# A change to a kernel

A Trainium2 kernel in raw Bass. Each change is traced through the code before it is run; then its result is given, and at the end why.

## The inputs

The reference program's inputs, by name, type and shape:

~~~text
x: float32 [32, 256, 256]
cond_1024: float32 [32, 256]
ctx_1024: float32 [32, 256, 256]
L0_xcond_W_mod: float32 [256, 1536]
L0_xcond_b_mod: float32 [1536]
L0_xcond_W_qkv: float32 [256, 768]
L0_xcond_b_qkv: float32 [768]
L0_xcond_W_proj: float32 [256, 256]
L0_xcond_b_proj: float32 [256]
L0_xcond_W_qc: float32 [256, 256]
L0_xcond_b_qc: float32 [256]
L0_xcond_W_kvc: float32 [256, 512]
L0_xcond_b_kvc: float32 [512]
L0_xcond_W_cproj: float32 [256, 256]
L0_xcond_b_cproj: float32 [256]
L0_xcond_W_mlp1: float32 [256, 1024]
L0_xcond_b_mlp1: float32 [1024]
L0_xcond_W_mlp2: float32 [1024, 256]
L0_xcond_b_mlp2: float32 [256]
~~~

## The kernel

This version passes the check below. Parts that the changes do not touch are left out, as marked.

~~~python
from contextlib import ExitStack
import concourse.bass as bass
from concourse import mybir
F32 = mybir.dt.float32
F16 = mybir.dt.float16
ALU = mybir.AluOpType
ACT = mybir.ActivationFunctionType
AX_X = mybir.AxisListType.X
P = 128
LN_EPS = 1e-6
TILES = 16
SHIFT_UNIT = 64.0
PLAN = {
    "max_self": (0, 0, 0), "exp_self": (0, 1, 6), "max_cross": (2, 1, 0), "exp_cross": (3, 0, 6),
    "load_x": (-2, 1, 13), "ln1": (-1, 0, 0), "norm1": (-1, 0, 6), "t1": (-1, 0, 8), "t1_hi": (-1, 0, 9),
    "t1_lo": (-1, 0, 10), "q": (-1, 0, 14), "q_hi": (-1, 0, 15), "q_lo": (-1, 0, 15), "stack_q": (-1, 1, 5),
    "k": (-1, 1, 2), "k_hi": (-1, 1, 2), "k_lo": (-1, 1, 6), "stack_k": (-1, 1, 6), "v": (-1, 1, 11),
    "v_hi": (-1, 1, 11), "split_self": (0, 0, 15), "m_self": (0, 1, 1), "m_copy_self": (0, 1, 2),
    "o_gather_self": (1, 0, 11), "o_recip_self": (1, 0, 12), "r_out_self": (1, 0, 15), "r_back_self": (1, 1, 1),
    "o_norm_self": (1, 1, 1), "o_hi_self": (1, 1, 3), "o_lo_self": (1, 1, 4), "rows_a": (0, 1, 1),
    "xr": (0, 1, 13), "proj": (1, 1, 6), "x2": (1, 1, 9), "x2_add": (1, 1, 12), "ln2": (1, 1, 13),
    "norm2": (2, 0, 1), "t2": (2, 0, 2), "t2_hi": (2, 0, 2), "t2_lo": (2, 0, 3), "qc": (2, 0, 5),
# ... lines 23 to 35 left out
BANK = {
# ... lines 37 to 39 left out
AHEAD = {
# ... lines 41 to 61 left out
PE_ORDER = ("m_self", "m_cross", "qc", "cproj", "tc", "kc", "t3", "mlp1_0", "mlp1_1", "mlp1_2", "mlp1_3", "vc", "t1",
            "proj", "mlp2", "q", "k", "v", "t2")
AV_AFTER = 6
class Batch:
    def __init__(self, n):
        self.n, self.pair, self.u = n, n // 2, n % 2
def moment(step, n):
    lag, half, slot = PLAN[step]
    return ((n + lag) * 2 + half) * TILES + slot - AHEAD.get(n, {}).get(step, 0)
# ... lines 71 to 86 left out
        def predecessors(turns):
            turns = [t[1:] for t in sorted(turns)]
            return dict(zip(turns[1:], turns))
# ... lines 90 to 93 left out
        for bank in set(BANK.values()):
# ... lines 95 to 98 left out
        self.last = max(max(at for _, at in self.steps), max(self.av))
def block_kernel(nc, x, cond, ctx_in, W_mod, b_mod, W_qkv, b_qkv, W_proj, b_proj, W_qc, b_qc, W_kvc, b_kvc,
                 W_cproj, b_cproj, W_mlp1, b_mlp1, W_mlp2, b_mlp2, out):
    NB, T, D = x.shape
    F = W_mlp1.shape[1]
    C, FC = D // P, F // P
    NH = 16
    HD = D // NH
    assert (NB, T, D, HD, C, FC) == (32, 256, 256, 16, 2, 8)
    PAIRS = NH // 2
    KINDS = ("self", "cross")
    line = Timeline(NB, KINDS)
    def slots(at, late_setup, last_setup=None):
        for slot in range(line.first, line.last + 1):
            if slot == 0:
                late_setup()
            if slot == 2 * TILES and last_setup:
                last_setup()
            at(slot, lambda step: line.steps.get((step, slot)))
    with ExitStack() as stack:
        def sb(name, shape, dt=F32):
            return stack.enter_context(nc.sbuf_tensor(name, shape, dt))
        def psum(name, banks):
            return stack.enter_context(nc.psum_tensor(name, [P, banks, 512], F32))
        def sem(name):
            return stack.enter_context(nc.semaphore(name))
        def sems(name):
            return [sem(f"{name}_{u}") for u in range(2)]
        max_ps, exp_ps, o_ps, dense_ps = psum("max_ps", 2), psum("exp_ps", 2), psum("o_ps", 1), psum("dense_ps", 3)
# ... lines 128 to 141 left out
        X = sb("X", [P, 2, 2, D])
        Ctx = sb("Ctx", [P, 2, D])
        XR = sb("XR", [P, 2, D])
        X2 = sb("X2", [P, 2, 2, D])
        XC = sb("XC", [P, 2, 2, D])
        X3 = sb("X3", [P, 2, D])
        Y = sb("Y", [P, 2, D])
        LN = ("1", "2", "c", "3")
# ... lines 150 to 157 left out
        rows_b = sb("rows_b", [P, 2, 2, D])
# ... lines 159 to 161 left out
        V = {k: sb(f"V_{k}", [P, 2, 2, NH, 2 * HD]) for k in KINDS}
# ... lines 163 to 167 left out
        o_sb = {k: sb(f"o_sb_{k}", [P, 2, C * T]) for k in KINDS}
        o_n = {k: sb(f"o_n_{k}", [P, C, T]) for k in KINDS}
        o_d = {k: sb(f"o_d_{k}", [P, 32]) for k in KINDS}
        o_r = {k: sb(f"o_r_{k}", [P, 32]) for k in KINDS}
        o_rb = {k: sb(f"o_rb_{k}", [P, C, T]) for k in KINDS}
        ot = {k: sb(f"ot_{k}", [P, 2, C, T], F16) for k in KINDS}
        G = sb("G", [P, FC, T])
        g_split = sb("g_split", [P, 2, FC, T], F16)
        def dram(name, shape, dt=F32):
            return nc.dram_tensor(name, shape, dt, kind="Internal").ap()
# ... lines 178 to 180 left out
        ready = {n: sem(f"ready_{n}") for n in BANK}
        taken = {n: sem(f"taken_{n}") for n in BANK}
        max_ready = {k: sem(f"max_ready_{k}") for k in KINDS}
        max_taken = {k: sem(f"max_taken_{k}") for k in KINDS}
# ... lines 185 to 188 left out
        o_copied = {k: sem(f"o_copied_{k}") for k in KINDS}
        o_recip = {k: sem(f"o_recip_{k}") for k in KINDS}
        o_mult = {k: sem(f"o_mult_{k}") for k in KINDS}
        ot_hi, ot_lo = ({k: sem(f"{n}_{k}") for k in KINDS} for n in ("ot_hi", "ot_lo"))
        stats_done, mv_done = ({k: sem(f"{n}_{k}") for k in LN} for n in ("stats", "mv"))
        norm_step = {k: sem(f"norm_step_{k}") for k in LN}
        hi_done = {n: sem(f"hi_{n}") for n in ("t1", "t2", "tc", "t3", "q", "k", "qc", "kc")}
        g_hi, g_lo = sem("g_hi"), sem("g_lo")
        xr_done, xc_done, xm_done = sem("xr_done"), sem("xc_done"), sem("xm_done")
        x2_done, y_done = sem("x2_done"), sem("y_done")
        x_in, c_in, stored = sems("x_in"), sems("c_in"), sems("stored")
        rows_a_in, rows_b_in = sems("rows_a_in"), sems("rows_b_in")
        stacked = {n: sems(f"stacked_{n}") for n in split}
        mrow_in = {k: sems(f"mrow_{k}") for k in KINDS}
        o_n_in, o_d_in, r_out, o_rb_in = (
            {k: sems(f"{n}_{k}") for k in KINDS} for n in ("o_n_in", "o_d_in", "r_out", "o_rb_in"))
        bias_in = sem("bias_in")
        setup_in, w_in = sem("setup_in"), [sem(f"w_in_{i}") for i in range(4)]
        w_hi_done, w_lo_done, late_in = sem("w_hi_done"), sem("w_lo_done"), sem("late_in")
        zeroed, ident_zero, ident_made, consts = sem("zeroed"), sem("ident_zero"), sem("ident_made"), sem("consts")
        pe_set, dve_set, act_set, sp_set = sem("pe_set"), sem("dve_set"), sem("act_set"), sem("sp_set")
        QKV_OF = {"q": "self", "k": "self", "qc": "cross", "kc": "cross"}
        STACK_DMAS = {"q": 6, "k": 6, "qc": 6, "kc": 6}
        PART = 3 * HD
        def dmas(b, n):
            return (b.pair + 1) * (16 * n)
        def wait_dmas_before(eng, pair_of_sems, b, n):
            if b.n == 0:
                return
            eng.wait_ge(pair_of_sems[1 - b.u], dmas(Batch(b.n - 1), n))
        def wait_count(eng, s, value):
            if value > 0:
                eng.wait_ge(s, value)
        def flat(t):
            return t[:].rearrange("p a b -> p (a b)")
# ... lines 224 to 227 left out
        W_ORDER = ("qkv", "mlp1", "kvc", "proj", "qc", "cproj", "mlp2")
        EARLY_W = W_ORDER[:-1]
        w_wait = {"qkv": (0, 16), "mlp1": (1, 16), "kvc": (2, 64), "proj": (2, 64), "qc": (2, 64), "cproj": (2, 64),
                  "mlp2": (3, 16)}
        STACKED_COLS = {"qkv": [(0, HD ** -0.5), (D, 1.0)], "qc": [(0, HD ** -0.5)], "kvc": [(0, 1.0)]}
        PLAIN_COLS = {"qkv": slice(2 * D, 3 * D), "qc": None, "kvc": slice(D, 2 * D)}
        def w_parts(name, w):
            parts = []
            for at, scale in STACKED_COLS.get(name, []):
                src = staged[name][:, :, at:at + D].rearrange("p k (g c a d) -> p k c a d g", g=4, c=C, a=2)
                dst = w[:, :, at:at + D].rearrange("p k (c a d g) -> p k c a d g", c=C, a=2, g=4)
                parts += [(src[:, k, c, a], dst[:, k, c, a], scale) for k in range(C) for c in range(C) for a in range(2)]
            cols = PLAIN_COLS.get(name, slice(0, w_shapes[name][1]))
            if cols is not None:
                parts.append((staged[name][:, :, cols], w[:, :, cols], 1.0))
            return parts
        def stacked_bias(src, at, a, c):
            return bass.AP(tensor=src.tensor, offset=at + 16 * a + 32 * c, ap=[[1, HD], [64, 4], [1, 1]])
        room = q_stack["cross"][:].rearrange("p u a b -> p (u a b)").bitcast(F32)
        MOD = room[0:NB, 0:6 * D]
# ... lines 248 to 264 left out
        def three(eng, dst, a_hi, a_lo, b_hi, b_lo, first=True, last=True):
            eng.matmul(dst, a_hi, b_hi, start=first, stop=False)
            eng.matmul(dst, a_hi, b_lo, start=False, stop=False)
            return eng.matmul(dst, a_lo, b_hi, start=False, stop=last)
# ... lines 269 to 271 left out
        def _(sp):
# ... lines 273 to 283 left out
            def load_weight(name):
                nc.sync.dma_start(staged[name], w_dram[name].rearrange("(k p) n -> p k n", p=P)
                                  ).then_inc(w_in[w_wait[name][0]], 16)
# ... lines 287 to 300 left out
            def late_setup():
                sp.wait_ge(dve_set, 12)
                nc.sync.dma_start(rows_a_dram[:, 0], MOD[:, 2 * D:3 * D]).then_inc(sp_set, 16)
                nc.sync.dma_start(rows_b_dram[:, 0], MOD[:, 5 * D:6 * D]).then_inc(sp_set, 16)
                nc.sync.dma_start(rows_a_dram[:, 1], gb_a).then_inc(sp_set, 16)
                nc.sync.dma_start(rows_b_dram[:, 1], gb_m).then_inc(sp_set, 16)
                nc.sync.dma_start(bc_dram, bc_row[0:1]).then_inc(sp_set, 16)
                sp.wait_ge(sp_set, 16 * 5)
                nc.sync.dma_start(bc_rows[:], bass.AP(tensor=bc_dram.tensor, offset=0, ap=[[0, P], [1, D]])).then_inc(sp_set, 16)
            def sp_wait(s, value):
                if value > 0:
                    sp.wait_ge(s, value)
            def load_x(b):
                sp_wait(xr_done, b.n - 1)
                sp_wait(norm_step["1"], (b.n - 1) * 3)
                nc.sync.dma_start(X[:, b.u], x[b.n:b.n + 1].rearrange("a (t p) d -> p (a t) d", p=P)
                                  ).then_inc(x_in[b.u], 16)
            def load_c(b):
                sp_wait(norm_step["c"], b.n * 3)
                nc.sync.dma_start(Ctx[:], ctx_in[b.n:b.n + 1].rearrange("a (t p) d -> p (a t) d", p=P)
                                  ).then_inc(c_in[b.u], 16)
            def load_rows(b, dst, src, s):
                row = src[b.n:b.n + 1].rearrange("a r d -> a (r d)")
                nc.sync.dma_start(dst[:, b.u].rearrange("p r d -> p (r d)"), row.to_broadcast([P, 2 * D])
                                  ).then_inc(s[b.u], 16)
            def do_stack(b, n):
                kind = QKV_OF[n]
                if kind == "cross" and b.n == 0:
                    sp.wait_ge(consts, 3)
                sp_wait(exp_ready[kind], (b.n - 1) * TILES)
                for sign, parts in ((1, (1, 2) if n[0] == "q" else (0, 1)), (0, (0,) if n[0] == "q" else (2,))):
                    sp_wait(hi_done[n] if sign else taken[n], b.n + 1)
                    stack_of = (q_stack if n[0] == "q" else k_stack)[kind]
                    for part in parts:
                        for ab in range(2):
                            at = 64 * ab + HD * part
                            nc.sync.dma_start(stack_of[at:at + HD, b.u], split[n][64 * ab:64 * ab + 64, sign]
                                              ).then_inc(stacked[n][b.u], 16)
            def mrow(b, kind):
                sp_wait(taken[f"m_{kind}"], b.n + 1)
                for ab in range(2):
                    nc.sync.dma_start(q_stack[kind][64 * ab + PART:64 * ab + PART + 2, b.u],
                                      mt[kind][16 * ab:16 * ab + 16]).then_inc(mrow_in[kind][b.u], 16)
            def o_gather(b, kind):
                sp_wait(o_recip[kind], b.n)
                sp_wait(o_copied[kind], b.n * 4 + 4)
                nc.sync.dma_start(o_d[kind][:], o_sb[kind][1:P:32].rearrange("p g (a e) -> p (g a) e", e=32)
                                  ).then_inc(o_d_in[kind][b.u], 16)
                sp_wait(ot_lo[kind], b.n)
                for g in range(2):
                    nc.sync.dma_start(o_n[kind][64 * g:64 * g + 64], o_sb[kind][0:P:2, g]
                                      ).then_inc(o_n_in[kind][b.u], 16)
            def r_store(b, kind):
                sp_wait(o_recip[kind], b.n + 1)
                flat = r_dram[kind][b.u].rearrange("j g (a e) -> (j g a) e", e=32)
                nc.sync.dma_start(flat, o_r[kind][:]).then_inc(r_out[kind][b.u], 16)
            def r_fetch(b, kind):
                sp_wait(r_out[kind][b.u], dmas(b, 1))
                sp_wait(o_mult[kind], b.n)
                for g in range(2):
                    rows = r_dram[kind][b.u, :, g]
                    (j_step, j_n), (e_step, e_n) = [tuple(v) for v in rows.ap]
                    nc.sync.dma_start(o_rb[kind][64 * g:64 * g + 64],
                                      bass.AP(tensor=rows.tensor, offset=rows.offset,
                                              ap=[[j_step, j_n], [0, HD], [e_step, e_n]])).then_inc(o_rb_in[kind][b.u], 16)
            def store(b):
                sp_wait(y_done, b.n + 1)
                nc.sync.dma_start(out[b.n:b.n + 1].rearrange("a (t p) d -> p (a t) d", p=P), Y[:]
                                  ).then_inc(stored[b.u], 16)
            def at(slot, due):
                if (b := due("load_x")):
                    load_x(b)
                if (b := due("rows_a")):
                    sp_wait(taken["proj"], b.n - 1)
                    load_rows(b, rows_a, rows_a_dram, rows_a_in)
                if (b := due("rows_b")):
                    sp_wait(taken["mlp2"], b.n - 1)
                    load_rows(b, rows_b, rows_b_dram, rows_b_in)
                if (b := due("load_c")):
                    load_c(b)
                for kind in KINDS:
                    if (b := due(f"m_copy_{kind}")):
                        mrow(b, kind)
                for n in split:
                    if (b := due(f"stack_{n}")):
                        do_stack(b, n)
                for kind in KINDS:
                    if (b := due(f"o_gather_{kind}")):
                        o_gather(b, kind)
                    if (b := due(f"r_out_{kind}")):
                        r_store(b, kind)
                    if (b := due(f"r_back_{kind}")):
                        r_fetch(b, kind)
                if (b := due("store")):
                    store(b)
            slots(at, late_setup)
            for u in range(2):
                sp.wait_ge(stored[u], 16 * NB // 2)
        @block.tensor
        def _(pe):
            pe.wait_ge(ident_made, 1)
            pe.wait_ge(dve_set, 1)
            for c in range(C):
                mm = pe.transpose(dense_ps[:, 0, c * NB:(c + 1) * NB], csil[:, c * P:(c + 1) * P], ident[0:NB, 0:NB])
            mm.then_inc(pe_set, 1)
            pe.wait_ge(dve_set, 2)
            for i in range(3):
                dst = (max_ps, max_ps, exp_ps)[i][0:NB, i % 2]
                for c in range(C):
                    mm = pe.matmul(dst, cT[:, c], (wm, wm2)[c][:, i * 512:(i + 1) * 512], start=c == 0, stop=c == C - 1)
            mm.then_inc(pe_set, 1)
            pe.wait_ge(dve_set, 3)
            for i, part in enumerate((0, 1, 3, 4)):
                for c in range(C):
                    mm = pe.transpose(dense_ps[:, 1, (2 * i + c) * NB:(2 * i + c + 1) * NB],
                                      MOD[:, part * D + c * P:part * D + (c + 1) * P], ident[0:NB, 0:NB])
            mm.then_inc(pe_set, 1)
            pe.wait_ge(dve_set, 5)
            pe.wait_ge(w_lo_done, 1)
# ... lines 420 to 453 left out
            def last_setup():
                pe.wait_ge(consts, 2)
            def tenant(b, unit):
                if (prev := line.tenant_before.get((unit, b.n))):
                    pe.wait_ge(taken[prev[0]], prev[1] + 1)
                return dense_ps[:, BANK[unit]]
            def turn(b, unit, k):
                pe.wait_ge(norm_step[k], b.n * 3 + 3)
                ps = tenant(b, unit)
                for c in range(C):
                    for t in range(2):
                        mm = pe.transpose(ps[:, c * T + t * P:c * T + (t + 1) * P], xn[k][:, t, c * P:(c + 1) * P], ident[:])
                mm.then_inc(ready[unit], 1)
            def features_out(b, unit, src, name, col):
                ps = tenant(b, unit)
                for m in range(2):
                    for c in range(C):
                        w = slice(col + m * P, col + (m + 1) * P)
                        mm = three(pe, ps[:, m * T:(m + 1) * T], w_hi[name][:, c, w], w_lo[name][:, c, w],
                                   src[:, 0, c], src[:, 1, c], c == 0, c == C - 1)
                mm.then_inc(ready[unit], 1)
            def tokens_out(b, unit, src, name, col):
                ps = tenant(b, unit)
                for t in range(2):
                    tok = slice(t * P, (t + 1) * P)
                    for c in range(C):
                        mm = three(pe, ps[:, t * D:(t + 1) * D], src[:, 0, c, tok], src[:, 1, c, tok],
                                   w_hi[name][:, c, col:col + D], w_lo[name][:, c, col:col + D], c == 0, c == C - 1)
                mm.then_inc(ready[unit], 1)
            def turn_maxima(b, kind):
                pe.wait_ge(mh_step[kind], b.n * 2 + 2)
                ps = tenant(b, f"m_{kind}")
                for qt in range(2):
                    mm = pe.transpose(ps[:, 0:P].bitcast(F16)[:, qt * P:(qt + 1) * P],
                                      mh_wide[kind][:, 32 * qt:32 * qt + P], ident16[:])
                mm.then_inc(ready[f"m_{kind}"], 1)
            def mlp2_part(b, part):
                t, half = part // 2, part % 2
                if part == 0:
                    pe.wait_ge(g_lo, b.n * 4 + 4)
                    tenant(b, "mlp2")
                ps = dense_ps[:, BANK["mlp2"]]
                tok = slice(t * P, (t + 1) * P)
                for f in range(half * FC // 2, (half + 1) * FC // 2):
                    mm = three(pe, ps[:, t * D:(t + 1) * D], g_split[:, 0, f, tok], g_split[:, 1, f, tok],
                               w_hi["mlp2"][:, f], w_lo["mlp2"][:, f], f == 0, f == FC - 1)
                if part == 3:
                    mm.then_inc(ready["mlp2"], 1)
            def maxima(kind, b, t):
                p = t // 2
                if t == 0:
                    for n in (("q", "k") if kind == "self" else ("qc", "kc")):
                        pe.wait_ge(stacked[n][b.u], dmas(b, STACK_DMAS[n]))
                    if (prev := line.max_before.get((kind, b.n))):
                        pe.wait_ge(max_taken[prev[0]], prev[1] * TILES + TILES)
                else:
                    pe.wait_ge(max_taken[kind], b.n * TILES + t)
                for qt in range(2):
                    for ab in range(2):
                        rows = slice(64 * ab, 64 * ab + PART)
                        mm = pe.matmul(max_ps[:, ab, qt * T:(qt + 1) * T], q_stack[kind][rows, b.u, p, qt * P:(qt + 1) * P],
                                       k_stack[kind][rows, b.u, p], start=True, stop=True, tile_position=(64 * ab, 0))
                        if qt == 1:
                            mm.then_inc(max_ready[kind], 1)
            def exps(kind, b, t):
                p = t // 2
# ... lines 520 to 548 left out
            def at(slot, due):
                if (m := line.max.get(slot)):
                    maxima(*m)
                if (e := line.exp.get(slot)):
                    exps(*e)
                if (v := line.av.get(slot)):
                    values(*v)
                for kind in KINDS:
                    if (b := due(f"m_{kind}")):
                        turn_maxima(b, kind)
                if (b := due("qc")):
                    pe.wait_ge(taken["t2"], b.n + 1)
                    features_out(b, "qc", xt["2"], "qc", 0)
                if (b := due("cproj")):
                    pe.wait_ge(ot_lo["cross"], b.n + 1)
                    tokens_out(b, "cproj", ot["cross"], "cproj", 0)
                if (b := due("tc")):
                    turn(b, "tc", "c")
                if (b := due("kc")):
                    pe.wait_ge(taken["tc"], b.n + 1)
                    features_out(b, "kc", xt["c"], "kvc", 0)
                if (b := due("t3")):
                    turn(b, "t3", "3")
                for i in range(4):
                    if (b := due(f"mlp1_{i}")):
                        pe.wait_ge(taken["t3"], b.n + 1)
                        features_out(b, f"mlp1_{i}", xt["3"], "mlp1", 2 * i * P)
                if (b := due("vc")):
                    tokens_out(b, "vc", xt["c"], "kvc", D)
                if (b := due("t1")):
                    turn(b, "t1", "1")
                if (b := due("proj")):
                    pe.wait_ge(ot_lo["self"], b.n + 1)
                    tokens_out(b, "proj", ot["self"], "proj", 0)
                for i in range(4):
                    if (b := due(f"mlp2_{i}")):
                        mlp2_part(b, i)
                if (b := due("q")):
                    pe.wait_ge(taken["t1"], b.n + 1)
                    features_out(b, "q", xt["1"], "qkv", 0)
                if (b := due("k")):
                    features_out(b, "k", xt["1"], "qkv", D)
                if (b := due("v")):
                    tokens_out(b, "v", xt["1"], "qkv", 2 * D)
                if (b := due("t2")):
                    turn(b, "t2", "2")
            slots(at, late_setup, last_setup)
        @block.scalar
        def _(act):
            def split_weight(name):
                s, value = w_wait[name]
                act.wait_ge(w_in[s], value)
                for src, dst, scale in w_parts(name, w_hi[name]):
                    last = nc.scalar.activation(dst, src, ACT.Copy, scale=scale)
                last.then_inc(w_hi_done, 1)
# ... lines 604 to 607 left out
            def late_setup():
                split_weight("mlp2")
            def turn_hi(b, unit, k, scales):
                act.wait_ge(ready[unit], b.n + 1)
                reader = {"1": "v", "2": "qc", "c": "vc", "3": "mlp1_3"}[k]
                wait_count(act, ready[reader], b.n)
                if scales is None:
                    last = nc.scalar.activation(xt[k][:, 0].rearrange("p c t -> p (c t)"), bank(unit), ACT.Copy)
                else:
                    for c in range(C):
                        last = nc.scalar.activation(xt[k][:, 0, c], bank(unit)[:, c * T:(c + 1) * T], ACT.Copy,
                                                    scale=scales[c])
                last.then_inc(hi_done[unit], 1)
            def bank(unit):
                return dense_ps[:, BANK[unit]]
            def project_hi(b, n, biases):
                act.wait_ge(ready[n], b.n + 1)
                wait_dmas_before(act, stacked[n], b, STACK_DMAS[n])
                for c in range(C):
                    last = nc.scalar.activation(split[n][:, 1, c], bank(n)[:, c * T:(c + 1) * T], ACT.Identity,
                                                bias=biases[c])
                last.then_inc(hi_done[n], 1)
            def keep_values(b, unit, kind):
                act.wait_ge(ready[unit], b.n + 1)
                wait_count(act, av_done[kind], (b.n - 1) * 4)
                nc.scalar.activation(V[kind][:, b.u].rearrange("p t h (e n) -> p (t h) e n", n=2)[:, :, :, 0],
                                     bank(unit).rearrange("p (h e) -> p h e", e=HD), ACT.Copy).then_inc(taken[unit], 1)
            act.wait_ge(consts, 1)
            def gelu_hi(b, i):
                act.wait_ge(taken[f"mlp1_{i}"], b.n + 1)
                if i == 0:
                    wait_count(act, ready["mlp2"], b.n)
                nc.scalar.activation(g_split[:, 0, 2 * i:2 * i + 2], G[:, 2 * i:2 * i + 2], ACT.Copy).then_inc(g_hi, 1)
            def at(slot, due):
                if (e := line.exp.get(slot)):
                    kind, b, t = e
                    if t % 4 == 0:
                        if t >= 8:
                            act.wait_ge(av_done[kind], b.n * 4 + t // 4 - 1)
                        elif (prev := line.exp_before.get((kind, b.n))):
                            act.wait_ge(av_done[prev[0]], prev[1] * 4 + t // 4 + 3)
                    act.wait_ge(exp_ready[kind], b.n * TILES + t + 2)
                    nc.scalar.activation(probs[:, t % 8:t % 8 + 2], exp_ps[:], ACT.Exp).then_inc(exp_taken[kind], 2)
                if (v := line.av.get(slot)):
                    kind, b, g = v
                    act.wait_ge(av_done[kind], b.n * 4 + g + 1)
                    if g == 0:
                        wait_dmas_before(act, o_d_in[kind], b, 1)
                        wait_dmas_before(act, o_n_in[kind], b, 2)
                    cols = slice((g % 2) * T, (g % 2 + 1) * T)
                    nc.scalar.activation(o_sb[kind][:, g % 2, (g // 2) * T:(g // 2 + 1) * T], o_ps[:, 0, cols], ACT.Copy).then_inc(o_copied[kind], 1)
                for kind in KINDS:
                    if (b := due(f"o_hi_{kind}")):
                        act.wait_ge(o_mult[kind], b.n + 1)
                        wait_count(act, ready["proj" if kind == "self" else "cproj"], b.n)
                        nc.scalar.activation(ot[kind][:, 0], o_n[kind][:], ACT.Copy).then_inc(ot_hi[kind], 1)
                if (b := due("tc_hi")):
                    turn_hi(b, "tc", "c", None)
                if (b := due("kc_hi")):
                    project_hi(b, "kc", [cols_c[:, C + c:C + c + 1] for c in range(C)])
                if (b := due("vc_hi")):
                    keep_values(b, "vc", "cross")
                if (b := due("t3_hi")):
                    if b.n == 0:
                        act.wait_ge(dve_set, 12)
                    turn_hi(b, "t3", "3", [cols_b_all[:, b.n, c:c + 1] for c in range(C)])
                if (b := due("gelu")):
                    nc.scalar.activation(gelu_primer[:], neg_half[:, 0:1], ACT.Gelu_apprx_tanh)
                    wait_count(act, g_lo, b.n * 4)
                    for i in range(4):
                        act.wait_ge(ready[f"mlp1_{i}"], b.n + 1)
                        for m in range(2):
                            f = 2 * i + m
                            last = nc.scalar.activation(G[:, f], bank(f"mlp1_{i}")[:, m * T:(m + 1) * T],
                                                        ACT.Gelu_apprx_tanh, bias=cols_b_all[:, b.n, C + f:C + f + 1])
                        last.then_inc(taken[f"mlp1_{i}"], 1)
                for i in range(4):
                    if (b := due(f"g_hi_{i}")):
                        gelu_hi(b, i)
                if (b := due("t1_hi")):
                    if b.n == 0:
                        act.wait_ge(dve_set, 6)
                    turn_hi(b, "t1", "1", [cols_a_all[:, b.n, 4 + c:5 + c] for c in range(C)])
                if (b := due("q_hi")):
                    project_hi(b, "q", [cols_a_all[:, b.n, c:c + 1] for c in range(C)])
                if (b := due("k_hi")):
                    project_hi(b, "k", [cols_a_all[:, b.n, C + c:C + c + 1] for c in range(C)])
                if (b := due("v_hi")):
                    keep_values(b, "v", "self")
                if (b := due("t2_hi")):
                    turn_hi(b, "t2", "2", None)
                if (b := due("qc_hi")):
                    project_hi(b, "qc", [cols_c[:, c:c + 1] for c in range(C)])
            slots(at, late_setup)
        @block.vector
        def _(dve):
# ... lines 704 to 706 left out
            chain = sem("dve_chain")
            links = [0]
            def then(ins):
                links[0] += 1
                ins.then_inc(chain, 1)
                dve.wait_ge(chain, links[0])
# ... lines 713 to 717 left out
            def split_weight(name):
                dve.wait_ge(w_hi_done, W_ORDER.index(name) + 1)
                for (src, dst, scale), (_, hi, _) in zip(w_parts(name, w_lo[name]), w_parts(name, w_hi[name])):
                    last = nc.vector.scalar_tensor_tensor(out=dst, in0=src, scalar=scale, in1=hi,
                                                          op0=ALU.mult, op1=ALU.subtract)
                last.then_inc(w_lo_done, 1)
# ... lines 724 to 771 left out
                nc.vector.tensor_tensor(bc_row, exp_ps[0:NB, 0, 0:D], b_rows["cproj"], ALU.add)
                nc.vector.tensor_tensor(gb_m, MOD[:, 5 * D:6 * D], b_rows["mlp2"], ALU.mult).then_inc(dve_set, 1)
# ... lines 774 to 777 left out
            def bank(unit):
                return dense_ps[:, BANK[unit]]
            def statistics(b, k, src):
                for t in range(2):
                    last = nc.vector.bn_stats(stats[k][:, t], src[:, t])
                last.then_inc(stats_done[k], 1)
                dve.wait_ge(stats_done[k], b.n + 1)
                wait_count(dve, norm_step[k], b.n * 3)
                for t in range(2):
                    last = nc.vector.bn_aggr(mv[k][:, t], stats[k][:, t])
                last.then_inc(mv_done[k], 1)
            def turn_lo(b, unit, k, scales):
                dve.wait_ge(hi_done[unit], b.n + 1)
                if scales is None:
                    last = nc.vector.tensor_tensor(xt[k][:, 1].rearrange("p c t -> p (c t)"), bank(unit),
                                                   xt[k][:, 0].rearrange("p c t -> p (c t)"), ALU.subtract)
                else:
                    for c in range(C):
                        last = nc.vector.scalar_tensor_tensor(out=xt[k][:, 1, c], in0=bank(unit)[:, c * T:(c + 1) * T],
                                                              scalar=scales[c], in1=xt[k][:, 0, c],
                                                              op0=ALU.mult, op1=ALU.subtract)
                last.then_inc(taken[unit], 1)
            def project_lo(b, n, biases):
                dve.wait_ge(hi_done[n], b.n + 1)
                for c in range(C):
                    last = nc.vector.scalar_tensor_tensor(out=split[n][:, 0, c], in0=bank(n)[:, c * T:(c + 1) * T],
                                                          scalar=biases[c], in1=split[n][:, 1, c],
                                                          op0=ALU.add, op1=ALU.subtract)
                last.then_inc(taken[n], 1)
            def split_maxima(b, kind):
                wait_count(dve, ready[f"m_{kind}"], b.n)
                dve.wait_ge(max_taken[kind], (b.n + 1) * TILES)
                view = mh[kind].rearrange("p q a s r -> p (q a) s r")
                top = mx[kind][:].rearrange("p q a r -> p (q a) r")
                nc.vector.tensor_scalar_mul(view[:, :, 0], top, -1.0 / SHIFT_UNIT).then_inc(mh_step[kind], 1)
                dve.wait_ge(mh_step[kind], b.n * 2 + 1)
                nc.vector.scalar_tensor_tensor(out=view[:, :, 1], in0=top, scalar=-1.0 / SHIFT_UNIT, in1=view[:, :, 0],
                                               op0=ALU.mult, op1=ALU.subtract).then_inc(mh_step[kind], 1)
            def at(slot, due):
                for kind in KINDS:
                    if (b := due(f"split_{kind}")):
                        split_maxima(b, kind)
                    if (b := due(f"m_copy_{kind}")):
                        dve.wait_ge(ready[f"m_{kind}"], b.n + 1)
                        wait_dmas_before(dve, mrow_in[kind], b, 2)
                        nc.vector.tensor_copy(mt[kind][:], bank(f"m_{kind}")[0:32, 0:P].bitcast(F16)
                                              ).then_inc(taken[f"m_{kind}"], 1)
                if (m := line.max.get(slot)):
                    kind, b, t = m
                    dve.wait_ge(max_ready[kind], b.n * TILES + t + 2)
                    nc.vector.tensor_reduce(mx[kind][:, :, :, t // 2].rearrange("p q a -> p a q"),
                                            max_ps[:].rearrange("p a (q k) -> p a q k", q=2), AX_X, ALU.max
                                            ).then_inc(max_taken[kind], 2)
                if (b := due("ln1")):
                    dve.wait_ge(x_in[b.u], dmas(b, 1))
                    statistics(b, "1", X[:, b.u])
                for kind in KINDS:
                    if (b := due(f"o_recip_{kind}")):
                        dve.wait_ge(o_d_in[kind][b.u], dmas(b, 1))
                        wait_dmas_before(dve, r_out[kind], b, 1)
                        nc.vector.reciprocal(o_r[kind][:], o_d[kind][:]).then_inc(o_recip[kind], 1)
                    if (b := due(f"o_lo_{kind}")):
                        dve.wait_ge(ot_hi[kind], b.n + 1)
                        nc.vector.tensor_tensor(ot[kind][:, 1], o_n[kind][:], ot[kind][:, 0], ALU.subtract
                                                ).then_inc(ot_lo[kind], 1)
                if (b := due("x3")):
                    dve.wait_ge(ready["cproj"], b.n + 1)
                    dve.wait_ge(xc_done, b.n + 1)
                    wait_count(dve, y_done, b.n)
                    nc.vector.tensor_tensor(X3[:].rearrange("p t d -> p (t d)"), bank("cproj"),
                                            XC[:, b.u].rearrange("p t d -> p (t d)"), ALU.add).then_inc(taken["cproj"], 1)
                if (b := due("ln3")):
                    dve.wait_ge(taken["cproj"], b.n + 1)
                    statistics(b, "3", X3)
                if (b := due("tc_lo")):
# ... lines 853 to 857 left out
                if (b := due("x2")):
                    dve.wait_ge(ready["proj"], b.n + 1)
                    dve.wait_ge(rows_a_in[b.u], dmas(b, 1))
                    wait_count(dve, xc_done, b.n - 1)
                    nc.vector.tensor_tensor(X2[:, b.u], bank("proj").rearrange("p (t d) -> p t d", t=2),
                                            rows_a[:, b.u, 0:1].to_broadcast([P, 2, D]), ALU.mult).then_inc(taken["proj"], 1)
                if (b := due("ln2")):
                    dve.wait_ge(x2_done, b.n + 1)
                    statistics(b, "2", X2[:, b.u])
                if (b := due("t1_lo")):
                    turn_lo(b, "t1", "1", [cols_a_all[:, b.n, 4 + c:5 + c] for c in range(C)])
                if (b := due("q_lo")):
                    project_lo(b, "q", [cols_a_all[:, b.n, c:c + 1] for c in range(C)])
                if (b := due("k_lo")):
                    project_lo(b, "k", [cols_a_all[:, b.n, C + c:C + c + 1] for c in range(C)])
                if (b := due("y")):
                    dve.wait_ge(ready["mlp2"], b.n + 1)
                    dve.wait_ge(rows_b_in[b.u], dmas(b, 1))
                    wait_dmas_before(dve, stored, b, 1)
                    nc.vector.tensor_tensor(Y[:], bank("mlp2").rearrange("p (t d) -> p t d", t=2),
                                            rows_b[:, b.u, 0:1].to_broadcast([P, 2, D]), ALU.mult).then_inc(taken["mlp2"], 1)
                if (b := due("t2_lo")):
                    turn_lo(b, "t2", "2", None)
                if (b := due("qc_lo")):
                    project_lo(b, "qc", [cols_c[:, c:c + 1] for c in range(C)])
                if (b := due("lnc")):
                    dve.wait_ge(c_in[b.u], dmas(b, 1))
                    statistics(b, "c", Ctx)
            slots(at, late_setup)
        @block.gpsimd
        def _(pool):
# ... lines 889 to 900 left out
            def late_setup():
                pool.wait_ge(w_hi_done, len(W_ORDER))
                nc.gpsimd.tensor_tensor(w_lo["mlp2"][:], staged["mlp2"], w_hi["mlp2"][:], ALU.subtract).then_inc(consts, 1)
            def last_setup():
                pool.wait_ge(sp_set, 16 * 6)
                nc.gpsimd.memset(k_stack["cross"][:], SHIFT_UNIT).then_inc(consts, 1)
            def normalise(b, k, src):
                pool.wait_ge(mv_done[k], b.n + 1)
                nc.gpsimd.tensor_scalar(ve[k][:], mv[k][:, :, 1], LN_EPS, 1.0, ALU.add, ALU.mult).then_inc(norm_step[k], 1)
                nc.gpsimd.tensor_scalar(nm[k][:], mv[k][:, :, 0], -1.0, 0.0, ALU.mult, ALU.add)
                pool.wait_ge(norm_step[k], b.n * 3 + 1)
                nc.gpsimd.tensor_tensor(rs[k][:], ve[k][:], neg_half[:], ALU.pow).then_inc(norm_step[k], 1)
                pool.wait_ge(norm_step[k], b.n * 3 + 2)
                unit = {"1": "t1", "2": "t2", "c": "tc", "3": "t3"}[k]
                wait_count(pool, ready[unit], b.n)
                for t in range(2):
                    last = nc.gpsimd.tensor_scalar(xn[k][:, t], src[:, t], nm[k][:, t:t + 1], rs[k][:, t:t + 1],
                                                   ALU.add, ALU.mult)
                last.then_inc(norm_step[k], 1)
            def at(slot, due):
                for kind in KINDS:
                    if (b := due(f"o_norm_{kind}")):
                        pool.wait_ge(o_n_in[kind][b.u], dmas(b, 2))
                        pool.wait_ge(o_rb_in[kind][b.u], dmas(b, 2))
                        nc.gpsimd.tensor_tensor(o_n[kind][:], o_n[kind][:], o_rb[kind][:], ALU.mult).then_inc(o_mult[kind], 1)
                if (b := due("norm1")):
                    normalise(b, "1", X[:, b.u])
                if (b := due("xr")):
                    pool.wait_ge(rows_a_in[b.u], dmas(b, 1))
                    wait_count(pool, x2_done, b.n)
                    nc.gpsimd.tensor_tensor(XR[:], X[:, b.u], rows_a[:, b.u, 1:2].to_broadcast([P, 2, D]), ALU.add
                                            ).then_inc(xr_done, 1)
                if (b := due("x2_add")):
                    pool.wait_ge(taken["proj"], b.n + 1)
                    pool.wait_ge(xr_done, b.n + 1)
                    nc.gpsimd.tensor_tensor(X2[:, b.u], X2[:, b.u], XR[:], ALU.add).then_inc(x2_done, 1)
                if (b := due("xc")):
                    pool.wait_ge(x2_done, b.n + 1)
                    wait_count(pool, taken["cproj"], b.n - 1)
                    nc.gpsimd.tensor_tensor(XC[:, b.u], X2[:, b.u],
                                            bc_rows[:].rearrange("p (a d) -> p a d", a=1).to_broadcast([P, 2, D]), ALU.add
                                            ).then_inc(xc_done, 1)
                if (b := due("xm")):
                    pool.wait_ge(taken["cproj"], b.n + 1)
                    pool.wait_ge(rows_b_in[b.u], dmas(b, 1))
                    pool.wait_ge(norm_step["3"], b.n * 3 + 3)
                    nc.gpsimd.tensor_tensor(X3[:], X3[:], rows_b[:, b.u, 1:2].to_broadcast([P, 2, D]), ALU.add
                                            ).then_inc(xm_done, 1)
                if (b := due("norm3")):
                    normalise(b, "3", X3)
                if (b := due("y_add")):
                    pool.wait_ge(taken["mlp2"], b.n + 1)
                    pool.wait_ge(xm_done, b.n + 1)
                    nc.gpsimd.tensor_tensor(Y[:], Y[:], X3[:], ALU.add).then_inc(y_done, 1)
                for i in range(4):
                    if (b := due(f"g_lo_{i}")):
                        pool.wait_ge(g_hi, b.n * 4 + i + 1)
                        nc.gpsimd.tensor_tensor(g_split[:, 1, 2 * i:2 * i + 2], G[:, 2 * i:2 * i + 2],
                                                g_split[:, 0, 2 * i:2 * i + 2], ALU.subtract).then_inc(g_lo, 1)
                if (b := due("norm2")):
                    normalise(b, "2", X2[:, b.u])
                if (b := due("normc")):
                    normalise(b, "c", Ctx)
            slots(at, late_setup, last_setup)
_INS = ["x", "cond_1024", "ctx_1024"] + [f"L0_xcond_{n}" for n in (
    "W_mod", "b_mod", "W_qkv", "b_qkv", "W_proj", "b_proj", "W_qc", "b_qc", "W_kvc", "b_kvc",
    "W_cproj", "b_cproj", "W_mlp1", "b_mlp1", "W_mlp2", "b_mlp2")]
def kernel(**inputs):
# ... lines 969 to 973 left out
    for name in _INS:
        a = np.ascontiguousarray(inputs[name])
        arrays[f"in_{name}"] = a
        args.append(nc.dram_tensor(f"in_{name}", a.shape, mybir.dt.from_np(a.dtype), kind="ExternalInput").ap())
    args.append(nc.dram_tensor("out_x", inputs["x"].shape, F32, kind="ExternalOutput").ap())
# ... lines 979 to 981 left out
~~~

## The check

Each version is built for the chip and then run in the instruction-level simulator with its race detector on. The run must end, and the outputs must be finite and agree with the reference within bounds. A version can fail by a data race, a semaphore race, a deadlock, NaN or inf, wrong values, a read of memory that it has not written, or a refusal by the build. The simulator fills memory that was never written with NaN and refuses most reads of bytes that still belong to an earlier tile.

## Change 1, to the kernel above

~~~diff
--- before.py
+++ after.py
@@ -195,7 +195,7 @@
         hi_done = {n: sem(f"hi_{n}") for n in ("t1", "t2", "tc", "t3", "q", "k", "qc", "kc")}
         g_hi, g_lo = sem("g_hi"), sem("g_lo")
         xr_done, xc_done, xm_done = sem("xr_done"), sem("xc_done"), sem("xm_done")
-        x2_done, y_done = sem("x2_done"), sem("y_done")
+        x2_done, y_done, half_ready = sem("x2_done"), sem("y_done"), sem("half_ready")
         x_in, c_in, stored = sems("x_in"), sems("c_in"), sems("stored")
         rows_a_in, rows_b_in = sems("rows_a_in"), sems("rows_b_in")
         stacked = {n: sems(f"stacked_{n}") for n in split}
@@ -207,6 +207,7 @@
         w_hi_done, w_lo_done, late_in = sem("w_hi_done"), sem("w_lo_done"), sem("late_in")
         zeroed, ident_zero, ident_made, consts = sem("zeroed"), sem("ident_zero"), sem("ident_made"), sem("consts")
         pe_set, dve_set, act_set, sp_set = sem("pe_set"), sem("dve_set"), sem("act_set"), sem("sp_set")
+        LAST = NB - 1
         QKV_OF = {"q": "self", "k": "self", "qc": "cross", "kc": "cross"}
         STACK_DMAS = {"q": 6, "k": 6, "qc": 6, "kc": 6}
         PART = 3 * HD
@@ -341,6 +342,16 @@
                 for ab in range(2):
                     nc.sync.dma_start(q_stack[kind][64 * ab + PART:64 * ab + PART + 2, b.u],
                                       mt[kind][16 * ab:16 * ab + 16]).then_inc(mrow_in[kind][b.u], 16)
+            def o_gather_last(b, kind):
+                sp_wait(ot_lo[kind], b.n)
+                sp_wait(o_mult[kind], b.n)
+                for c in range(C):
+                    sp_wait(o_copied[kind], b.n * 4 + 2 * c + 2)
+                    for g in range(2):
+                        nc.sync.dma_start(o_rb[kind][64 * g:64 * g + 64, c], o_sb[kind][1:P:2, g, c * T:(c + 1) * T]
+                                          ).then_inc((o_d_in, o_n_in)[c][kind][b.u], 16)
+                        nc.sync.dma_start(o_n[kind][64 * g:64 * g + 64, c], o_sb[kind][0:P:2, g, c * T:(c + 1) * T]
+                                          ).then_inc((o_d_in, o_n_in)[c][kind][b.u], 16)
             def o_gather(b, kind):
                 sp_wait(o_recip[kind], b.n)
                 sp_wait(o_copied[kind], b.n * 4 + 4)
@@ -364,6 +375,12 @@
                                       bass.AP(tensor=rows.tensor, offset=rows.offset,
                                               ap=[[j_step, j_n], [0, HD], [e_step, e_n]])).then_inc(o_rb_in[kind][b.u], 16)
             def store(b):
+                if b.n == LAST:
+                    for t in range(2):
+                        sp_wait(y_done, b.n + 1 + t)
+                        nc.sync.dma_start(out[b.n:b.n + 1, t * P:(t + 1) * P].rearrange("a p d -> p (a d)"), Y[:, t]
+                                          ).then_inc(stored[b.u], 16)
+                    return
                 sp_wait(y_done, b.n + 1)
                 nc.sync.dma_start(out[b.n:b.n + 1].rearrange("a (t p) d -> p (a t) d", p=P), Y[:]
                                   ).then_inc(stored[b.u], 16)
@@ -386,16 +403,16 @@
                         do_stack(b, n)
                 for kind in KINDS:
                     if (b := due(f"o_gather_{kind}")):
-                        o_gather(b, kind)
-                    if (b := due(f"r_out_{kind}")):
+                        (o_gather_last if kind == "cross" and b.n == LAST else o_gather)(b, kind)
+                    if (b := due(f"r_out_{kind}")) and not (kind == "cross" and b.n == LAST):
                         r_store(b, kind)
-                    if (b := due(f"r_back_{kind}")):
+                    if (b := due(f"r_back_{kind}")) and not (kind == "cross" and b.n == LAST):
                         r_fetch(b, kind)
                 if (b := due("store")):
                     store(b)
             slots(at, late_setup)
             for u in range(2):
-                sp.wait_ge(stored[u], 16 * NB // 2)
+                sp.wait_ge(stored[u], 16 * NB // 2 + 16 * (u == LAST % 2))
         @block.tensor
         def _(pe):
             pe.wait_ge(ident_made, 1)
@@ -490,13 +507,17 @@
             def mlp2_part(b, part):
                 t, half = part // 2, part % 2
                 if part == 0:
+                    pe.wait_ge(g_lo, b.n * 4 + 2)
+                    tenant(b, "mlp2")
+                if part == 1:
                     pe.wait_ge(g_lo, b.n * 4 + 4)
-                    tenant(b, "mlp2")
                 ps = dense_ps[:, BANK["mlp2"]]
                 tok = slice(t * P, (t + 1) * P)
                 for f in range(half * FC // 2, (half + 1) * FC // 2):
                     mm = three(pe, ps[:, t * D:(t + 1) * D], g_split[:, 0, f, tok], g_split[:, 1, f, tok],
                                w_hi["mlp2"][:, f], w_lo["mlp2"][:, f], f == 0, f == FC - 1)
+                if part == 1 and b.n == LAST:
+                    mm.then_inc(half_ready, 1)
                 if part == 3:
                     mm.then_inc(ready["mlp2"], 1)
             def maxima(kind, b, t):
@@ -657,7 +678,7 @@
                     cols = slice((g % 2) * T, (g % 2 + 1) * T)
                     nc.scalar.activation(o_sb[kind][:, g % 2, (g // 2) * T:(g // 2 + 1) * T], o_ps[:, 0, cols], ACT.Copy).then_inc(o_copied[kind], 1)
                 for kind in KINDS:
-                    if (b := due(f"o_hi_{kind}")):
+                    if (b := due(f"o_hi_{kind}")) and not (kind == "cross" and b.n == LAST):
                         act.wait_ge(o_mult[kind], b.n + 1)
                         wait_count(act, ready["proj" if kind == "self" else "cproj"], b.n)
                         nc.scalar.activation(ot[kind][:, 0], o_n[kind][:], ACT.Copy).then_inc(ot_hi[kind], 1)
@@ -682,7 +703,7 @@
                                                         ACT.Gelu_apprx_tanh, bias=cols_b_all[:, b.n, C + f:C + f + 1])
                         last.then_inc(taken[f"mlp1_{i}"], 1)
                 for i in range(4):
-                    if (b := due(f"g_hi_{i}")):
+                    if (b := due(f"g_hi_{i}")) and b.n < LAST - 1:
                         gelu_hi(b, i)
                 if (b := due("t1_hi")):
                     if b.n == 0:
@@ -832,11 +853,20 @@
                     dve.wait_ge(x_in[b.u], dmas(b, 1))
                     statistics(b, "1", X[:, b.u])
                 for kind in KINDS:
-                    if (b := due(f"o_recip_{kind}")):
+                    if (b := due(f"o_recip_{kind}")) and kind == "cross" and b.n == LAST:
+                        dve.wait_ge(ready["cproj"], b.n)
+                        for c in range(C):
+                            dve.wait_ge((o_d_in, o_n_in)[c][kind][b.u], b.pair * 16 * (c + 1) + 16 * 4)
+                            then(nc.vector.reciprocal(o_rb[kind][:, c], o_rb[kind][:, c]))
+                            then(nc.vector.tensor_tensor(o_n[kind][:, c], o_n[kind][:, c], o_rb[kind][:, c], ALU.mult))
+                            then(nc.vector.tensor_copy(ot[kind][:, 0, c], o_n[kind][:, c]))
+                            last = nc.vector.tensor_tensor(ot[kind][:, 1, c], o_n[kind][:, c], ot[kind][:, 0, c], ALU.subtract)
+                        last.then_inc(ot_lo[kind], 1)
+                    elif b:
                         dve.wait_ge(o_d_in[kind][b.u], dmas(b, 1))
                         wait_dmas_before(dve, r_out[kind], b, 1)
                         nc.vector.reciprocal(o_r[kind][:], o_d[kind][:]).then_inc(o_recip[kind], 1)
-                    if (b := due(f"o_lo_{kind}")):
+                    if (b := due(f"o_lo_{kind}")) and not (kind == "cross" and b.n == LAST):
                         dve.wait_ge(ot_hi[kind], b.n + 1)
                         nc.vector.tensor_tensor(ot[kind][:, 1], o_n[kind][:], ot[kind][:, 0], ALU.subtract
                                                 ).then_inc(ot_lo[kind], 1)
@@ -870,12 +900,32 @@
                     project_lo(b, "q", [cols_a_all[:, b.n, c:c + 1] for c in range(C)])
                 if (b := due("k_lo")):
                     project_lo(b, "k", [cols_a_all[:, b.n, C + c:C + c + 1] for c in range(C)])
-                if (b := due("y")):
+                if (b := due("y")) and b.n == LAST:
+                    dve.wait_ge(rows_b_in[b.u], dmas(b, 1))
+                    wait_dmas_before(dve, stored, b, 1)
+                    dve.wait_ge(xm_done, b.n + 1)
+                    for t in range(2):
+                        dve.wait_ge(half_ready if t == 0 else ready["mlp2"], 1 if t == 0 else b.n + 1)
+                        then(nc.vector.tensor_tensor(Y[:, t], bank("mlp2")[:, t * D:(t + 1) * D], rows_b[:, b.u, 0], ALU.mult))
+                        nc.vector.tensor_tensor(Y[:, t], Y[:, t], X3[:, t], ALU.add).then_inc(y_done, 1)
+                elif b:
                     dve.wait_ge(ready["mlp2"], b.n + 1)
                     dve.wait_ge(rows_b_in[b.u], dmas(b, 1))
                     wait_dmas_before(dve, stored, b, 1)
                     nc.vector.tensor_tensor(Y[:], bank("mlp2").rearrange("p (t d) -> p t d", t=2),
                                             rows_b[:, b.u, 0:1].to_broadcast([P, 2, D]), ALU.mult).then_inc(taken["mlp2"], 1)
+                for i in range(4):
+                    if (b := due(f"g_hi_{i}")) and b.n >= LAST - 1:
+                        dve.wait_ge(taken[f"mlp1_{i}"], b.n + 1)
+                        if i == 0:
+                            dve.wait_ge(ready["mlp2"], b.n)
+                            dve.wait_ge(g_hi, b.n * 4)
+                            dve.wait_ge(g_lo, b.n * 4)
+                        nc.vector.tensor_copy(g_split[:, 0, 2 * i:2 * i + 2], G[:, 2 * i:2 * i + 2]).then_inc(g_hi, 1)
+                    if (b := due(f"g_lo_{i}")) and b.n >= LAST - 1:
+                        dve.wait_ge(g_hi, b.n * 4 + i + 1)
+                        nc.vector.tensor_tensor(g_split[:, 1, 2 * i:2 * i + 2], G[:, 2 * i:2 * i + 2],
+                                                g_split[:, 0, 2 * i:2 * i + 2], ALU.subtract).then_inc(g_lo, 1)
                 if (b := due("t2_lo")):
                     turn_lo(b, "t2", "2", None)
                 if (b := due("qc_lo")):
@@ -919,7 +969,7 @@
                 last.then_inc(norm_step[k], 1)
             def at(slot, due):
                 for kind in KINDS:
-                    if (b := due(f"o_norm_{kind}")):
+                    if (b := due(f"o_norm_{kind}")) and not (kind == "cross" and b.n == LAST):
                         pool.wait_ge(o_n_in[kind][b.u], dmas(b, 2))
                         pool.wait_ge(o_rb_in[kind][b.u], dmas(b, 2))
                         nc.gpsimd.tensor_tensor(o_n[kind][:], o_n[kind][:], o_rb[kind][:], ALU.mult).then_inc(o_mult[kind], 1)
@@ -948,12 +998,12 @@
                                             ).then_inc(xm_done, 1)
                 if (b := due("norm3")):
                     normalise(b, "3", X3)
-                if (b := due("y_add")):
+                if (b := due("y_add")) and b.n < LAST:
                     pool.wait_ge(taken["mlp2"], b.n + 1)
                     pool.wait_ge(xm_done, b.n + 1)
                     nc.gpsimd.tensor_tensor(Y[:], Y[:], X3[:], ALU.add).then_inc(y_done, 1)
                 for i in range(4):
-                    if (b := due(f"g_lo_{i}")):
+                    if (b := due(f"g_lo_{i}")) and b.n < LAST - 1:
                         pool.wait_ge(g_hi, b.n * 4 + i + 1)
                         nc.gpsimd.tensor_tensor(g_split[:, 1, 2 * i:2 * i + 2], G[:, 2 * i:2 * i + 2],
                                                 g_split[:, 0, 2 * i:2 * i + 2], ALU.subtract).then_inc(g_lo, 1)
~~~

### Trace

1. Hunks in diff order:
- Adds semaphore `half_ready`, and `LAST = 31`.
- `o_gather_last`: DMAs `o_sb` to `o_rb` and `o_n` per `c`, incrementing `o_d_in` (c=0) or `o_n_in` (c=1).
- `store`: two half DMAs for batch 31, incrementing `stored[1]`.
- SP `at`: cross `r_out` and `r_back` skipped for 31. The final wait is raised by 16.
- `mlp2_part`: `g_lo` wait split over parts 0 and 1, for every batch. Part 1 of batch 31 increments `half_ready`.
- ScalarE: skips cross `o_hi` at 31 and `g_hi` at 30 and 31.
- VectorE: cross reciprocal, multiply and split for 31; `y` of 31 by halves; `g_hi` and `g_lo` for 30 and 31.
- GpSimd: skips cross `o_norm` at 31, `y_add` at 31, and `g_lo` at 30 and 31.

2. Does the gather count meet its waits? Batch 31 has pair 15, u 1. Odd batches 1 to 29 give `o_d_in[cross][1]` 15·16 = 240 and `o_n_in` 15·32 = 480. The new code adds four DMAs of 16 per `c`. The waits are `15*16*1+64` = 304 and `15*16*2+64` = 544, which are exactly the full totals. A partial DMA increment cannot meet them early.

3. Are the gather's sources complete? For c=0 it waits `o_copied` 126, for c=1 it waits 128. ScalarE writes `o_sb[:, g % 2, (g // 2) * T:...]`: groups 0 and 1 fill column block 0, groups 2 and 3 fill block 1. These match. The destinations are free: `sp_wait(ot_lo, 31)` covers readers of `o_n`, and `sp_wait(o_mult, 31)` covers readers of `o_rb`. Shapes are 64 partitions by 256 on both sides; the partition step of 2 is in dim 0.

4. Are all odd rows of `o_sb` denominators? The old code read only `1:P:32`; the new one reads `1:P:2`. `keep_values` writes only index 0 of each pair in `V`, so the odd columns come from an initial fill. That fill is in left-out lines, and `values` is partly left out, so this cannot be settled here. A uniform fill would give the same sum in all 16 odd rows.

5. New VectorE block, cross 31. Each dependent pair has `then`, which waits on the chain count, so the same-engine read-after-write hazard that the Trainium skill's "VectorE: DVE Perf Modes" describes is closed. `ready["cproj"] >= 31` means batch 30's matmuls have read `ot`. `ot_lo` reaches 32, which PE's batch-31 `cproj` waits for. The last c=0 subtraction has no increment, but c=1's increment comes later on the same queue, behind further chain waits, and the passing `turn_lo` has the same shape. Reciprocal, multiply and copy are SBUF operations with legal dtypes.

6. Who still waits on what was removed? `o_recip`, `r_out`, `o_rb_in`, `o_mult` and `ot_hi` for cross 31 are awaited only by steps also skipped. `elif b:` keeps the ordinary path for self and for cross below 31. `taken["mlp2"]` stays at 31: `rows_b` waits at most for 30, and the printed `y_add` of 31 is skipped. A later tenant would need 32; the bank order is partly left out, but `mlp2` of the final batch has no printed successor batch.

7. GELU split. For batch 30 VectorE waits `taken[mlp1_i]` 31, `ready["mlp2"]` 30, `g_hi` 120 and `g_lo` 120 before its first increment, so ScalarE and GpSimd increments are ordered before VectorE's. It then raises `g_hi` to 124 and `g_lo` to 124; batch 31 reaches 128. ScalarE's `gelu` of 31 waits `g_lo` 124 before rewriting `G`. At each `i` the low part waits for the high part.

8. `mlp2_part` part 0 uses f = 0..3, produced by i = 0 and 1, so `4n+2` suffices (first trip 2, batch 15 is 62, last 126). Part 1 uses f = 4..7 and waits `4n+4`. Parts 2 and 3 follow on PE. The tenant wait remains in part 0.

9. Final store. GpSimd gives `y_done` 31; VectorE adds two, and the stores wait 32 and 33. VectorE waits `stored[0]` 256, which orders batch 30's `Y` use and its increment ahead. `stored[1]` ends at 15·16+32 = 272, and the last wait is 256+16 = 272. While half 0 is stored, VectorE writes only `Y[:, 1]`. `xm_done` 32 orders `X3`.

10. What orders the half-bank read against PE? `dense_ps[:, BANK["mlp2"]]` is one bank of 512 fp32. Part 1 finishes columns 0..255 and runs `mm.then_inc(half_ready, 1)`. VectorE waits `half_ready` 1 and reads `bank("mlp2")[:, t * D:(t + 1) * D]` with t=0, columns 0..255, all 128 partitions. PE parts 2 and 3 then write columns 256..511 of the same bank on all four quadrants. Their only waits were in parts 0 and 1; nothing in parts 2 or 3 waits for VectorE.

11. Do slots separate them? `slots` is only program order per engine, so it orders nothing between PE and VectorE. Formerly `dve.wait_ge(ready["mlp2"], b.n + 1)` came before any read, after part 3. Part 2's first matmul has `start=True`, which clears bits but not data, so the bytes of half 0 survive. The access itself still overlaps: the Trainium skill's "PSUM — Partial Sum Buffer" states that a TensorE write and a VectorE access to one bank and quadrant at once collide even at disjoint columns, and asks for guarding by bank.

12. Does passing code share a bank in this way? `max_ps` is read after `max_ready` and rewritten after `max_taken`. The `o_ps` halves alternate by `g % 2`, but PE's wait in `values` is left out, so whether disjoint halves overlap there is unknown. That leaves some doubt whether column-disjoint use is reported.

13. Weighing: counts, liveness and operand rules close on the printed lines. The denominator rows rest on an unseen fill. The open fault is in batch 31: VectorE's half-0 read of the `mlp2` bank is unordered with PE's parts 2 and 3. The forecast is a race reported as a PSUM bank conflict, with a pass possible if only byte overlap counts.

Verdict before the run: it fails with a data race (chance of passing: 45 in 100).

### Result

The version failed with a data race.

~~~text
PsumBankConflict: PSUM bank conflict (core 0): DVE READ(dense_ps) and the earlier PE WRITE(dense_ps) both use PSUM bank 6, partitions 0-31, and nothing orders them: the earlier instruction is PE instruction #13032 and engine DVE is only synchronized with PE instructions through #13012.
Prior Instruction I-18524 :  PE Matmult out=[dt.float32@dense_ps_set+768:[[1536, 128], [1, 256]]] in=[dt.float16@mlp2_lo_set+1536:[[2048, 128], [1, 256]], dt.float16@g_split_set+1664:[[4096, 128], [1, 128]]] start_tensor_calc=False stop_tensor_calc=False tile_size=(128, 128) tile_position=(0, 0) 
Current Instruction I-26523 : DVE TensorTensor wait:S[half_ready]>=1 out=[dt.float32@Y_set:[[512, 128], [1, 256]]] in=[dt.float32@dense_ps_set+512:[[1536, 128], [1, 256]], dt.float32@rows_b_set+512:[[1024, 128], [1, 256]]] op=AluOpType.mult  update:S[dve_chain]++1
~~~

## Trying a fix

Step 10 found it: VectorE's half-0 read at `dense_ps` offset 512 is ordered through PE #13012 by `half_ready`, while PE #13032 writes half 1 at offset 768 in the same bank 6. Half 1 needs another bank; `max_ps` is free after cross batch 31's last reduction.

~~~diff
--- before.py
+++ after.py
@@ -513,7 +513,11 @@
                     pe.wait_ge(g_lo, b.n * 4 + 4)
                 ps = dense_ps[:, BANK["mlp2"]]
+                dst = ps[:, t * D:(t + 1) * D]
+                if t == 1 and b.n == LAST:
+                    pe.wait_ge(max_taken["cross"], NB * TILES)
+                    dst = max_ps[:, 0, 0:D]
                 tok = slice(t * P, (t + 1) * P)
                 for f in range(half * FC // 2, (half + 1) * FC // 2):
-                    mm = three(pe, ps[:, t * D:(t + 1) * D], g_split[:, 0, f, tok], g_split[:, 1, f, tok],
+                    mm = three(pe, dst, g_split[:, 0, f, tok], g_split[:, 1, f, tok],
                                w_hi["mlp2"][:, f], w_lo["mlp2"][:, f], f == 0, f == FC - 1)
                 if part == 1 and b.n == LAST:
@@ -907,5 +911,6 @@
                     for t in range(2):
                         dve.wait_ge(half_ready if t == 0 else ready["mlp2"], 1 if t == 0 else b.n + 1)
-                        then(nc.vector.tensor_tensor(Y[:, t], bank("mlp2")[:, t * D:(t + 1) * D], rows_b[:, b.u, 0], ALU.mult))
+                        src = bank("mlp2")[:, 0:D] if t == 0 else max_ps[:, 0, 0:D]
+                        then(nc.vector.tensor_tensor(Y[:, t], src, rows_b[:, b.u, 0], ALU.mult))
                         nc.vector.tensor_tensor(Y[:, t], Y[:, t], X3[:, t], ALU.add).then_inc(y_done, 1)
                 elif b:
~~~

Half 0 stays in bank 6 and half 1 goes to `max_ps`, so the early read meets no PE write. `max_taken["cross"]` reaches 32·16 = 512, which orders the last reduction before the reuse, and `ready["mlp2"]` orders the half-1 read. No new allocation is needed. The remaining risk is a fault the first stop hid, chiefly the denominator rows with their unseen fill, or the final store; the printed counts for the store close. Chance of passing: 86 in 100.

The patched version passed the check.

The run confirms that separate banks close the conflict and that no second fault shows in the check; the patched version was not run on a chip. This cures the fault. The early half-0 read stays, and nothing of the change is given up; `max_ps` is borrowed at the end. That no later step uses `max_ps` rests partly on left-out lines, among them those of `exps` and of the schedule; the pass bears it out for this check. The forecast's doubt over the denominator rows is settled for this check, since those lines stayed as they were.

## Why change 1 failed

The deciding rule is in the Trainium skill's "PSUM — Partial Sum Buffer": ordering between engines goes by bank and quadrant, not by bytes. Before the change, `dve.wait_ge(ready["mlp2"], b.n + 1)` put the read after part 3. A chip would be exposed too: the page measured the collision error for TensorE writes against VectorE reads overlapping in time, and says colliding readers mostly get wrong data. This kernel on a chip: not run.

The trace in hindsight. The forecast was right, by the true cause. Steps 10 and 11 decided it, and both hold.

Step 12 left open whether disjoint columns are reported; the message settles that they are. Step 4 rested on a left-out fill of `V`, and step 6 on a partly left-out bank order; the patched version passes with both untouched, so neither fails this check.

To carry over. When a change lets one engine read part of a PSUM bank early, check whether another engine still accesses any columns of that bank in the same quadrants with nothing that orders the two accesses, since disjoint columns do not separate them.
